# A change to a kernel

A Trainium2 kernel in raw Bass. Each change is traced through the code before it is run; then its result is given, and at the end why.

## The inputs

From the reference program:

~~~python
kernel_name = 'mk_prb_d4_jaxref_r8_4963f0'
~~~

The reference program's inputs, by name, type and shape:

~~~text
L0_attn_hidden_states: float32 [2, 2048, 128]
L0_attn_in_proj_w: float32 [128, 512]
L0_attn_conv_w: float32 [256, 4]
L0_attn_conv_b: float32 [256]
L0_attn_x_proj_w: float32 [256, 96]
L0_attn_dt_proj_w: float32 [64, 256]
L0_attn_dt_proj_b: float32 [256]
L0_attn_dt_ln_w: float32 [64]
L0_attn_b_ln_w: float32 [16]
L0_attn_c_ln_w: float32 [16]
L0_attn_A_log: float32 [256, 16]
L0_attn_D_skip: float32 [256]
L0_attn_out_proj_w: float32 [256, 128]
L0_attn_input_ln_w: float32 [128]
L0_attn_pre_moe_ln_w: float32 [128]
L0_attn_gate_w: float32 [128, 512]
L0_attn_up_w: float32 [128, 512]
L0_attn_down_w: float32 [512, 128]
L0_ffn_gate_w: float32 [32, 128]
L0_ffn_expert_gate: float32 [32, 64, 128]
L0_ffn_expert_up: float32 [32, 64, 128]
L0_ffn_expert_down: float32 [32, 128, 64]
L0_ffn_shared_gate_w: float32 [64, 128]
L0_ffn_shared_up_w: float32 [64, 128]
L0_ffn_shared_down_w: float32 [128, 64]
L1_attn_attention_mask: int32 [4, 512]
L1_attn_Wk: float32 [128, 128]
L1_attn_bk: float32 [128]
L1_attn_Wka: float32 [128, 128]
L1_attn_bka: float32 [128]
L1_attn_Wv: float32 [128, 128]
L1_attn_bv: float32 [128]
L1_attn_gamma: float32 [128]
L1_attn_beta: float32 [128]
L1_ffn_router_w: float32 [128, 4]
L1_ffn_router_b: float32 [4]
L1_ffn_load_balancer: float32 [4]
L1_ffn_sw_w1: float32 [128, 512]
L1_ffn_sw_w3: float32 [128, 512]
L1_ffn_sw_w2: float32 [512, 128]
L1_ffn_me_eq_w: float32 [128, 128]
L1_ffn_me_eq_b: float32 [128]
L1_ffn_me_wv: float32 [128, 128]
L1_ffn_me_bv: float32 [128]
L1_ffn_me_wo: float32 [128, 128]
L1_ffn_me_bo: float32 [128]
L1_ffn_me_c1w: float32 [128, 256]
L1_ffn_me_c1b: float32 [256]
L1_ffn_me_c2w: float32 [256, 128]
L1_ffn_me_c2b: float32 [128]
L1_ffn_ce_syn_w: float32 [128, 128]
L1_ffn_ce_syn_b: float32 [128]
L1_ffn_ce_wv: float32 [128, 128]
L1_ffn_ce_bv: float32 [128]
L1_ffn_ce_wo: float32 [128, 128]
L1_ffn_ce_bo: float32 [128]
L1_ffn_ce_n1g: float32 [128]
L1_ffn_ce_n1b: float32 [128]
L1_ffn_ce_f1w: float32 [128, 256]
L1_ffn_ce_f1b: float32 [256]
L1_ffn_ce_f2w: float32 [256, 128]
L1_ffn_ce_f2b: float32 [128]
L1_ffn_ce_n2g: float32 [128]
L1_ffn_ce_n2b: float32 [128]
L1_ffn_ce_gen_w: float32 [128, 128]
L1_ffn_ce_gen_b: float32 [128]
L1_ffn_ml_w1: float32 [128, 512]
L1_ffn_ml_b1: float32 [512]
L1_ffn_ml_w2: float32 [512, 128]
L1_ffn_ml_b2: float32 [128]
L2_attn_qkv_w: float32 [384, 128]
L2_attn_proj_w: float32 [128, 128]
L2_attn_proj_b: float32 [128]
L2_attn_curvature: float32 [1, 4, 1, 1]
L2_ffn_weight: float32 [128, 128]
L3_attn_Wq: float32 [128, 128]
L3_attn_bq: float32 [128]
L3_attn_Wk: float32 [128, 128]
L3_attn_bk: float32 [128]
L3_attn_Wv: float32 [128, 128]
L3_attn_bv: float32 [128]
L3_attn_Wo: float32 [128, 128]
L3_attn_bo: float32 [128]
L3_ffn_Wq: float32 [128, 512]
L3_ffn_Wkv: float32 [128, 1024]
L3_ffn_Ws: float32 [128, 8]
L3_ffn_Wo: float32 [8, 64, 128]
L3_ffn_bo: float32 [8, 128]
~~~

## The kernel

This version passes the check below. Parts that the changes do not touch are left out, as marked.

~~~python
from contextlib import ExitStack, contextmanager
import numpy as np
import concourse.bass as bass
from concourse import mybir
F32 = mybir.dt.float32
BF16 = mybir.dt.bfloat16
ALU = mybir.AluOpType
ACT = mybir.ActivationFunctionType
AX = mybir.AxisListType
B, S, D = 2, 2048, 128
T = B * S
CH = 512
NC = T // CH
CPB = S // CH
NT = T // 128
# ... lines 16 to 19 left out
        self.at, n = {}, 0
# ... lines 21 to 72 left out
    def ps(self, name, shape, dt=F32):
        return self.stack.enter_context(self.nc.psum_tensor(f"{self.name}_{name}", shape, dt))
    def sem(self, name):
        self.sems.append(self.nc.alloc_semaphore(f"{self.name}_{name}"))
        return self.sems[-1]
def wait(eng, sem, value, alone=None):
    eng.wait_ge(sem, value)
    if alone is not None:
        eng.sem_inc(alone, 1)
class Steps:
    def __init__(self, eng, sem):
        self.eng, self.sem, self.base, self.k = eng, sem, 0, 0
# ... lines 85 to 111 left out
        ps = sc.ps("ps", [128, NC * CH])
# ... lines 113 to 155 left out
def linear(nc, name, jobs):
    with Scope(nc, name) as sc:
        ps = sc.ps("ps", [128, NC * CH])
        ready, act_done, dve_done = sc.sem("ready"), sc.sem("act_done"), sc.sem("dve_done")
        counts = {"act": 0, "dve": 0}
        before = []
# ... lines 162 to 167 left out
        def place(job, b, k):
# ... lines 169 to 213 left out
def expert_blocks(nc, name, src, blocks, weights, dst, resid, bias=None):
# ... lines 215 to 217 left out
    with Scope(nc, name) as sc:
# ... lines 219 to 224 left out
        with nc.Block() as block:
            @block.tensor
            def _(pe):
# ... lines 228 to 233 left out
                with pe.Fori(0, NC) as c:
                    for j, blk in enumerate(blocks):
# ... lines 236 to 238 left out
                        if blk.get("up") is not None:
                            last = pe.matmul(u_ps[0:m[j], j % 2, :], blk["up"], cols(src, c), start=True, stop=True)
                        if blk.get("sel") is not None:
                            last = pe.matmul(w_ps[0:m[j], j % 2, :], blk["sel"], cols(weights, c), start=True, stop=True)
# ... lines 243 to 340 left out
def selective_scan(nc, dt, xs, zs, bc, bc_sel, A, D_skip, ident):
    NSEG = S // SEG
    with Scope(nc, "scan") as sc:
# ... lines 344 to 354 left out
        alone, pool_waits = sc.sem("dve_waits"), sc.sem("pool_waits")
# ... lines 356 to 506 left out
def router_logits(pe, ps, src, w, n, biases=None, ones=None):
    for t in range(NT):
        out = ps[:, t * n:(t + 1) * n]
        last = not biases
        mm = pe.matmul(out, src[:, t * 128:(t + 1) * 128], w, start=True, stop=last)
# ... lines 512 to 528 left out
        ps = sc.ps("ps", [128, T], BF16)
# ... lines 530 to 551 left out
def route_groups(nc, src, router, tri, w):
    groups, kept, k = 8, 4, 8
    with Scope(nc, "route0") as sc:
        score, work = sc.sb("score", [128, NT, NE0]), sc.sb("work", [128, NT, NE0])
# ... lines 556 to 558 left out
        ps = sc.ps("ps", [128, NT * NE0])
        own, logits_ready, scored = sc.sem("dve_step"), sc.sem("logits_ready"), sc.sem("scored")
# ... lines 561 to 623 left out
def route_softmax(nc, src, router, biases, ones_row, tri, w):
    with Scope(nc, "route1") as sc:
# ... lines 626 to 628 left out
        ps = sc.ps("ps", [128, NT * NE1])
        own, logits_ready, shifted, exped = sc.sem("dve_step"), sc.sem("logits_ready"), sc.sem("shifted"), sc.sem("exped")
# ... lines 631 to 698 left out
        ps = sc.ps("ps", [128, 8, CH])
# ... lines 700 to 721 left out
def four_experts(nc, x, xn, C, W, sel, ident_b):
    with Scope(nc, "l1f") as sc:
# ... lines 724 to 728 left out
        def part(name, j):
# ... lines 730 to 748 left out
def token_major(nc, name, src, w, n, dst):
    per = CH // n
    with Scope(nc, name) as sc:
        ps = sc.ps("ps", [128, NT * n])
        made, copied = sc.sem("made"), sc.sem("copied")
# ... lines 754 to 766 left out
def head_inputs(nc, xn, W, cos, sin, jobs):
# ... lines 768 to 771 left out
    with Scope(nc, "hi") as sc:
# ... lines 773 to 779 left out
        def part(tile, n, q):
            j, c = steps_of[n]
            return tile[:, j, q, c * CH:(c + 1) * CH]
        def slot(k, eng_steps):
# ... lines 784 to 786 left out
        with nc.Block() as block:
            @block.tensor
            def _(pe):
                def project(n):
                    j, c = steps_of[n]
                    if n >= 2:
                        pe.wait_ge(rotated, n - 1)
                    pe.matmul(a_ps[:, n % 2, :], jobs[j]["w"], cols(xn, c), start=True, stop=True)
                    pe.matmul(t_ps[:, n % 2, :], jobs[j]["ws"], cols(xn, c), start=True, stop=True).then_inc(projected, 1)
# ... lines 796 to 803 left out
            def _(act):
# ... lines 805 to 821 left out
                def mids(n):
                    act.wait_ge(rested, n + 1)
                    act.activation(part(parts, n, 1), rest[:, n % 4, :], ACT.Copy).then_inc(mid, 1)
                    act.wait_ge(t_rested, n + 1)
                    act.activation(part(t_parts, n, 1), t_rest[:, n % 4, :], ACT.Copy).then_inc(t_mid, 1)
# ... lines 827 to 829 left out
            def _(dve):
# ... lines 831 to 853 left out
                def rests(n):
# ... lines 855 to 857 left out
                    dve.tensor_tensor(rest[:, n % 4, :], a[:, n % 4, :], part(parts, n, 0), ALU.subtract).then_inc(rested, 1)
                def lows(n):
                    dve.wait_ge(mid, n + 1)
                    dve.tensor_tensor(part(parts, n, 2), rest[:, n % 4, :], part(parts, n, 1), ALU.subtract).then_inc(low, 1)
# ... lines 862 to 864 left out
            def _(pool):
                def rests(n):
# ... lines 867 to 869 left out
                    pool.tensor_tensor(t_rest[:, n % 4, :], time[:, n % 4, :], part(t_parts, n, 0), ALU.subtract).then_inc(t_rested, 1)
                def lows(n):
                    pool.wait_ge(t_mid, n + 1)
                    pool.tensor_tensor(part(t_parts, n, 2), t_rest[:, n % 4, :], part(t_parts, n, 1), ALU.subtract).then_inc(t_low, 1)
# ... lines 874 to 890 left out
        ps = sc.ps("ps", [128, 3, 2, 128], BF16)
# ... lines 892 to 922 left out
def load_stacks(sp, q_dst, k_dst, qd, kd, head, b, sem, rows=HD, at=0):
# ... lines 924 to 928 left out
def row_extremes(nc, name, loads, rows, heads, m, op, mask, ident_b):
    with Scope(nc, name) as sc:
        q, k = sc.sb("q", [64 + rows, 2, S], BF16), sc.sb("k", [64 + rows, 2, S], BF16)
        mt = sc.sb("mt", [128, 2, ST])
        ps = sc.ps("ps", [128, 2, S])
        loaded = [sc.sem("loaded0"), sc.sem("loaded1")]
        scored, reduced, kept, alone = sc.sem("scored"), sc.sem("reduced"), sc.sem("kept"), sc.sem("dve_waits")
        n_dma = [0]
        pairs = heads // 2
        with nc.Block() as block:
            @block.sync
            def _(sp):
                with sp.Fori(0, B) as b:
                    with sp.Fori(0, pairs) as hp:
                        for p in range(2):
                            sp.wait_ge(scored, ((b * pairs + hp) * 2 + (p + 1 - 2)) * ST + 2 * ST)
# ... lines 945 to 947 left out
            def _(pe):
                pe.sem_inc(scored, 2 * ST)
                with pe.Fori(0, B * pairs) as hp:
                    for p in range(2):
                        pe.wait_ge(loaded[p], (hp + 1) * (16 * n_dma[0]))
                        for i in range(ST):
                            pe.wait_ge(reduced, (hp * 2 + p) * ST + (i + 1))
                            n = (i + 1) * 128
                            for o in range(0, n, CH):
                                w = min(CH, n - o)
                                diagonal = o + w == n
                                half = slice(64 * (o // CH % 2), 64 * (o // CH % 2) + rows)
# ... lines 960 to 963 left out
                            mm.then_inc(scored, 1)
            @block.vector
            def _(dve):
                dve.sem_inc(reduced, 2)
                with dve.Fori(0, B * pairs) as hp:
                    for p in range(2):
                        for i in range(ST):
                            dve.wait_ge(scored, (hp * 2 + p) * ST + (i + 1 + 2 * ST))
                            n = (i + 1) * 128
                            dve.tensor_reduce(mt[:, p, i:i + 1], ps[:, i % 2, 0:n], AX.X, op).then_inc(reduced, 1)
                        wait(dve, reduced, (hp * 2 + p) * ST + (ST + 2), alone)
                        dve.tensor_copy(m[:, bass.ds((hp * 2 + p) * ST, ST)], mt[:, p, :]).then_inc(kept, 1)
                        wait(dve, kept, hp * 2 + (p + 1), alone)
STEPS = [(qc, st, 128 * max(st - 4 * qc, 0)) for qc in range(CPB) for st in range(4 * qc + 4)]
def causal_pass(nc, name, loads, rows, pairs, head0, values, o_dram, z_dram, mask_b, ident_b, chain=None):
    nh = 2 * len(STEPS)
    SP_RING, P_RING = 3, 4
    with Scope(nc, name) as sc:
        q, k = sc.sb("q", [64 + rows, 2, S], BF16), sc.sb("k", [64 + rows, 2, S], BF16)
        vq = sc.sb("vq", [128, ST, 4, 32])
        P = sc.sb("P", [128, P_RING, 2, CH])
        o_sb = sc.sb("o_sb", [128, S])
        s_ps, o_ps = sc.ps("s_ps", [128, SP_RING, 2, CH]), sc.ps("o_ps", [128, CH])
        loaded, v_ready = sc.sem("loaded"), sc.sem("v_ready")
        scored, exped, summed = sc.sem("scored"), sc.sem("exped"), sc.sem("summed")
        o_copied, o_stored, pool_step = sc.sem("o_copied"), sc.sem("o_stored"), sc.sem("pool_step")
        alone, sp_waits = sc.sem("pool_waits"), sc.sem("sp_waits")
        n_dma = [0]
        ch = chain(sc, P, s_ps) if chain else None
        with nc.Block() as block:
            @block.sync
            def _(sp):
                with sp.Fori(0, pairs) as hp:
# ... lines 997 to 1003 left out
                    wait(sp, o_copied, hp * CPB + (CPB + 1), sp_waits)
# ... lines 1005 to 1011 left out
            def _(pool):
                pool.memset(vq[:, :, :, :], 1.0).then_inc(pool_step, 1)
                pool.wait_ge(pool_step, 1)
                with pool.Fori(0, pairs) as hp:
                    wait(pool, summed, (hp + 1) * nh, alone)
# ... lines 1017 to 1020 left out
            def _(pe):
                pe.sem_inc(summed, nh)
                def score(hp, n):
                    qc, st, lo = STEPS[n // 2]
                    slot = n % SP_RING
                    pe.wait_ge(ch["freed"] if ch else exped, hp * nh + (n + 1 if n >= SP_RING else SP_RING))
                    diagonal = st >= 4 * qc
                    for v in range(2):
                        at = slice(64 * v, 64 * v + rows)
                        mm = pe.matmul(s_ps[:, slot, v, lo:CH], k[at, n % 2, st * 128:(st + 1) * 128],
                                       q[at, n % 2, qc * CH + lo:(qc + 1) * CH], start=True, stop=not diagonal)
                    if diagonal:
                        for v in range(2):
                            mm = pe.matmul(s_ps[:, slot, v, lo:lo + 128], ident_b, mask_b, start=False, stop=True)
                    mm.then_inc(scored, 1)
                def weigh(hp, n):
                    qc, st, lo = STEPS[n // 2]
                    pe.wait_ge(exped, hp * nh + (n + 1 + SP_RING))
                    if st == 0:
                        pe.wait_ge(o_copied, hp * CPB + (qc + 1))
                    for v in range(2):
                        j = 2 * (n % 2) + v
                        mm = pe.matmul(o_ps[32 * j:32 * j + 32, lo:CH], vq[:, st, j, :], P[:, n % P_RING, v, lo:CH],
                                       start=(st == 0), stop=(st == 4 * qc + 3))
                    mm.then_inc(summed, 1)
# ... lines 1046 to 1059 left out
            def _(act):
# ... lines 1061 to 1063 left out
                act.sem_inc(exped, SP_RING)
                with act.Fori(0, pairs) as hp:
                    for n in range(nh):
                        lo = STEPS[n // 2][2]
                        act.wait_ge(scored, hp * nh + (n + 1))
                        act.wait_ge(summed, hp * nh + (n + 1 - P_RING + nh))
                        act.activation(P[:, n % P_RING, :, lo:CH], s_ps[:, n % SP_RING, :, lo:CH], ACT.Exp).then_inc(exped, 1)
            @block.vector
            def _(dve):
                dve.sem_inc(o_copied, 1)
                with dve.Fori(0, pairs) as hp:
                    def collect(qc):
                        dve.wait_ge(summed, hp * nh + (sum(2 * (4 * c + 4) for c in range(qc + 1)) + nh))
# ... lines 1077 to 1131 left out
def hyperbolic(nc, C, W, qd, kd, qtd, ktd, m_hyp, values, o_dram, z_dram, io, ident_b, masks):
# ... lines 1133 to 1137 left out
    with Scope(nc, "hyp") as sc:
# ... lines 1139 to 1155 left out
        def chain(sc2, P, s_ps):
# ... lines 1157 to 1161 left out
            clipped, rooted, added, logged, shifted = (sc2.sem(n) for n in ("clipped", "rooted", "added", "logged", "shifted"))
            cosh_done, scaled = sc2.sem("arccosh"), sc2.sem("scaled")
            own_a, exp_raw = sc2.sem("act_step"), sc2.sem("exp_raw")
            RING = 3
# ... lines 1166 to 1169 left out
            def pe_part(pe, hp, s_ps):
                for qc in range(CPB):
                    for half in range(2):
                        n = qc * 2 + half
                        if n == 0:
                            pe.wait_ge(freed, hp * (2 * len(STEPS)) + RING)
                        if n >= RING:
                            pe.wait_ge(m_done, hp * 8 + (n - RING + 1))
# ... lines 1178 to 1182 left out
            def dve_part(dve, hp, nh, scored, exped, collect):
                for n in range(8):
                    dve.wait_ge(spread, hp * 8 + (n + 1))
                    dve.tensor_copy(mb[:, n // 2, 2 * (n % 2):2 * (n % 2) + 2, :], s_ps[:, n % RING, :, :]).then_inc(m_done, 1)
                dve.wait_ge(m_done, hp * 8 + 8)
                def clip(n):
                    lo = STEPS[n // 2][2]
                    dve.wait_ge(scored, hp * nh + (n + 1))
                    dve.wait_ge(exp_raw, hp * nh + (n + 1))
                    dve.tensor_scalar(a[:, n % 4, :, lo:], s_ps[:, n % RING, :, lo:], least, None, ALU.max).then_inc(freed, 1)
                    dve.wait_ge(freed, hp * nh + (n + 1 + RING))
# ... lines 1194 to 1205 left out
                def shift(n):
                    qc, _, lo = STEPS[n // 2]
                    half = n % 2
                    dve.wait_ge(logged, hp * nh + (n + 1))
                    dve.tensor_tensor(u[:, n % 4, :, lo:], u[:, n % 4, :, lo:], mb[:, qc, 2 * half:2 * half + 2, lo:],
                                      ALU.subtract).then_inc(shifted, 1)
                def hide(n):
                    qc, st, lo = STEPS[n // 2]
                    dve.wait_ge(exp_raw, hp * nh + (n + 5))
                    if st >= 4 * qc:
                        keep = masks["seen"].unsqueeze(1).to_broadcast([128, 2, 128])
                        dve.tensor_tensor(P[:, n % 4, :, lo:lo + 128], P[:, n % 4, :, lo:lo + 128], keep, ALU.mult).then_inc(exped, 1)
                    else:
                        dve.sem_inc(exped, 1)
# ... lines 1220 to 1235 left out
            def act_part(act, pairs, nh, scored, exped, summed):
                act.sem_inc(exped, RING)
                act.sem_inc(freed, RING)
# ... lines 1239 to 1251 left out
                def score(hp, n):
                    lo = STEPS[n // 2][2]
                    at = u[:, n % 4, :, lo:]
                    act.wait_ge(scaled, hp * nh + (n + 1))
                    steps(act.activation(at, at, ACT.Ln))
                    act.activation(at, at, ACT.Exp, scale=-1.0).then_inc(logged, 1)
                def exps(hp, n):
                    lo = STEPS[n // 2][2]
                    act.wait_ge(shifted, hp * nh + (n + 1))
                    act.wait_ge(summed, hp * nh + (n + 1 - 4 + nh))
                    act.activation(P[:, n % 4, :, lo:], u[:, n % 4, :, lo:], ACT.Exp).then_inc(exp_raw, 1)
# ... lines 1263 to 1276 left out
def column_softmax_sums(nc, qd, kd, r_dram):
    NHD, G, RING, E_RING, LAG = B * 16, 8, 3, 12, 10
    HALF = S // 2
    rows = NP * HD
    FIRST, LOOP = 2, 6
    N_LOOP = (NHD - FIRST) // LOOP
    with Scope(nc, "cs") as sc:
        q, k = sc.sb("q", [128, 2, S], BF16), sc.sb("k", [128, 2, S], BF16)
        E = sc.sb("E", [128, E_RING, 2, HALF])
        neg, z = sc.sb("neg", [128, 2, G, 2]), sc.sb("z", [128, 2, G, 2])
# ... lines 1287 to 1289 left out
        s_ps, r_ps = sc.ps("s_ps", [128, RING, HALF]), sc.ps("r_ps", [128, 2, CH])
        loaded, r_stored = [sc.sem("loaded0"), sc.sem("loaded1")], [sc.sem("r_stored0"), sc.sem("r_stored1")]
        scored, maxed, exped = sc.sem("scored"), sc.sem("maxed"), sc.sem("exped")
        gap_ready, gap_exped, w_ready = sc.sem("gap_ready"), sc.sem("gap_exped"), sc.sem("w_ready")
        summed, r_copied, own, cleared = sc.sem("summed"), sc.sem("r_copied"), sc.sem("dve_step"), sc.sem("cleared")
        sp_waits, alone = sc.sem("sp_waits"), sc.sem("dve_waits")
        n_dma = 4 * NP
        class Segment:
# ... lines 1298 to 1305 left out
            def slot(self, t, ring, per_tile=1):
# ... lines 1307 to 1311 left out
        with nc.Block() as block:
            @block.sync
            def _(sp):
                def get(it, p):
                    head = it * 2 + p
                    for base in (0, 64):
                        for slot in range(NP):
                            at = slice(base + slot * HD, base + (slot + 1) * HD)
                            for dst, src, stack in ((q, qd, Q_STACK), (k, kd, K_STACK)):
                                sp.dma_start(dst[at, p, :], src[stack[slot], :, bass.ds(head, 1), :].rearrange("x e n -> x (e n)"))\
# ... lines 1322 to 1329 left out
                with sp.Fori(0, NHD // 2 - 1) as it:
                    for p in range(2):
                        wait(sp, scored, (it * 2 + (p + 1)) * (2 * ST), sp_waits)
# ... lines 1333 to 1339 left out
            def _(pe):
                def score(seg, t, h):
                    p, i, u = (t // ST) % 2, t % ST, 2 * t + h
                    if i == 0 and h == 0:
                        pe.wait_ge(loaded[p], seg.count(8 * n_dma, (t // ST // 2 + 1) * 16 * n_dma))
                    pe.wait_ge(exped, seg.count(2 * ST, u + 1))
                    for c in range(2):
                        half = slice(64 * c, 64 * c + 64)
                        at = slice((2 * h + c) * CH, (2 * h + c + 1) * CH)
                        mm = pe.matmul(s_ps[:, seg.slot(u, RING, 2), c * CH:(c + 1) * CH], k[half, p, i * 128:(i + 1) * 128],
                                       q[half, p, at], start=True, stop=True)
                    mm.then_inc(scored, 1)
                def add_up(seg, t):
# ... lines 1353 to 1356 left out
                    for a in range(4):
                        weight = w[:, g, t % G, a // 2:a // 2 + 1].to_broadcast([128, 32])
                        mm = pe.matmul(r_ps[32 * a:32 * a + 32, t // ST % 2, :], weight,
                                       E[:, seg.slot(t, E_RING), a // 2, (a % 2) * CH:(a % 2 + 1) * CH],
                                       start=(i == 0), stop=(i == ST - 1))
                    mm.then_inc(summed, 1)
                def emit(seg):
                    for t in seg.tiles():
                        score(seg, t, 0)
                        score(seg, t, 1)
# ... lines 1367 to 1369 left out
                last = Segment(N_LOOP - 1, LOOP)
                for t in range(LOOP * ST - LAG, LOOP * ST):
                    add_up(last, t)
            @block.scalar
            def _(act):
                def emit(seg):
                    for t in seg.tiles():
# ... lines 1377 to 1379 left out
                        for h in range(2):
                            u = 2 * t + h
                            act.wait_ge(maxed, seg.count(2 * ST, u + 1))
                            act.activation(E[:, seg.slot(t, E_RING), h, :], s_ps[:, seg.slot(u, RING, 2), :], ACT.Exp,
                                           bias=neg[:, g, j, h:h + 1], accum_out=z[:, g, j, h:h + 1]).then_inc(exped, 1)
# ... lines 1385 to 1389 left out
            def _(dve):
                dve.memset(q[:, :, :], 0.0).then_inc(cleared, 1)
                dve.memset(k[:, :, :], 0.0).then_inc(cleared, 1)
                dve.sem_inc(exped, RING)
# ... lines 1394 to 1397 left out
                def gaps(seg, t):
                    g = (t // G) % 2
                    steps(dve.tensor_reduce(low[:, :, 0], neg[:, g, :, :], AX.X, ALU.min))
                    if seg.it is not None or t >= G:
                        dve.wait_ge(w_ready, seg.count(ST // G, t // G))
                    dve.tensor_tensor(gap[:, :, :], low[:, :, :].to_broadcast([128, G, 2]), neg[:, g, :, :],
                                      ALU.subtract).then_inc(gap_ready, 1)
                def weights(seg, t):
                    g = (t // G) % 2
                    dve.wait_ge(gap_exped, seg.count(ST // G, t // G + 1))
                    steps(dve.tensor_tensor(z[:, g, :, :], z[:, g, :, :], gap[:, :, :], ALU.mult))
                    steps(dve.tensor_reduce(total[:, :, 0], z[:, g, :, :], AX.X, ALU.add))
                    steps(dve.reciprocal(total[:, :, :], total[:, :, :]))
                    if seg.it is not None or t >= 2 * G:
                        dve.wait_ge(summed, seg.count(ST, t // G * G - G))
                    dve.tensor_tensor(w[:, g, :, :], gap[:, :, :], total[:, :, :].to_broadcast([128, G, 2]),
                                      ALU.mult).then_inc(w_ready, 1)
# ... lines 1415 to 1419 left out
                def emit(seg):
                    groups = seg.n * (ST // G)
                    def done():
                        for t in seg.tiles():
                            for h in range(2):
                                u, j, g = 2 * t + h, t % G, (t // G) % 2
                                dve.wait_ge(scored, seg.count(2 * ST, u + 1))
                                dve.tensor_reduce(neg[:, g, j, h:h + 1], s_ps[:, seg.slot(u, RING, 2), :], AX.X, ALU.max,
                                                  negate=True).then_inc(maxed, 1)
                                if j == G - 1 and h == 1:
                                    wait(dve, maxed, seg.count(2 * ST, u + 1), alone)
                                    gaps(seg, t)
                                if j == 1 and h == 0 and (seg.it is not None or t >= G):
                                    weights(seg, t - G)
# ... lines 1434 to 1444 left out
                last = Segment(N_LOOP - 1, LOOP)
                weights(last, LOOP * ST - 1)
                collect(last, LOOP - 1)
def embed_attention(nc, x, xn, C, W, io):
    with Scope(nc, "l3a") as sc:
# ... lines 1450 to 1456 left out
        project_parts(nc, "l3p", xn, [
            (W["W" + n], 1.0, W["b" + n], [(q, g, dram[q, :, :, c, :]) for q in range(3) for c, g in enumerate(groups)])
# ... lines 1459 to 1463 left out
        load(nc, "load_r", [(r[c * HD:(c + 1) * HD, :].rearrange("x (e t) -> x e t", t=128),
                             spread[c].unsqueeze(0).to_broadcast([HD, NT, 128])) for c in range(16)])
        small(nc, "vr", [("dve", lambda e: e.tensor_tensor(a[:, :], a[:, :], r[:, :], ALU.mult))])
        linear(nc, "l3o", [dict(terms=[(W["Wo"], a)], dst=x, by="dve", bias=W["bo"], add=x)])
def route_top3(nc, src, router, tri, s):
    with Scope(nc, "route3") as sc:
        sel, rank = sc.sb("sel", [128, NT, NH3]), sc.sb("rank", [128, NT, NH3])
        gt, eq = (sc.sb(n, [128, NT, NH3, NH3]) for n in ("gt", "eq"))
        ps = sc.ps("ps", [128, NT * NH3])
        own, logits_ready, scored = sc.sem("dve_step"), sc.sem("logits_ready"), sc.sem("scored")
        with nc.Block() as block:
# ... lines 1475 to 1478 left out
            def _(act):
                act.wait_ge(logits_ready, 1)
                act.activation(s.rearrange("p t e -> p (t e)"), ps[:, :], ACT.Sigmoid).then_inc(scored, 1)
            @block.vector
            def _(dve):
                steps = Steps(dve, own)
                dve.wait_ge(scored, 1)
                top_mask(dve, steps, s, sel[:, :, :], TOP3, NH3, tri, gt[:, :, :, :], eq[:, :, :, :], rank[:, :, :])
                steps(dve.tensor_tensor(s, s, sel[:, :, :], ALU.mult))
def start_output(nc, x, s, bo, ident, acc):
    with Scope(nc, "start") as sc:
        sT = sc.sb("sT", [NH3, 2, 4, 128])
        s_ps, a_ps = sc.ps("s_ps", [128, 2, CH]), sc.ps("a_ps", [128, 2, 4, 128])
        turned, turned_sb, added, copied = sc.sem("turned"), sc.sem("turned_sb"), sc.sem("added"), sc.sem("copied")
        with nc.Block() as block:
            @block.tensor
            def _(pe):
                for q in range(NT // 4):
                    if q >= 2:
                        pe.wait_ge(turned_sb, q - 1)
                    for t in range(4):
                        mm = pe.transpose(s_ps[0:NH3, q % 2, t * 128:(t + 1) * 128], s[:, 4 * q + t, :], ident)
                    mm.then_inc(turned, 1)
                    pe.wait_ge(turned_sb, q + 1)
                    if q >= 2:
                        pe.wait_ge(copied, q - 1)
                    for t in range(4):
                        tile = 4 * q + t
                        pe.matmul(a_ps[:, q % 2, t, :], x[:, tile * 128:(tile + 1) * 128], ident, start=True, stop=False)
                        mm = pe.matmul(a_ps[:, q % 2, t, :], sT[:, q % 2, t, :], bo, start=False, stop=True)
                    mm.then_inc(added, 1)
            @block.vector
            def _(dve):
                for q in range(NT // 4):
                    dve.wait_ge(turned, q + 1)
                    if q >= 2:
                        dve.wait_ge(added, q - 1)
                    dve.tensor_copy(sT[:, q % 2, :, :].rearrange("p t n -> p (t n)"), s_ps[0:NH3, q % 2, :]).then_inc(turned_sb, 1)
# ... lines 1517 to 1523 stand in the diff
        v = sc.sb("v", [128, 2, ST, DH3])
        P = sc.sb("P", [128, RING, 2, CH])
        mx, neg = sc.sb("mx", [128, 2, 4, 2]), sc.sb("neg", [128, 2, 4])
        lift = sc.sb("lift", [128, 2, CH])
        ones_f = sc.sb("ones_f", [128, 2])
# ... lines 1529 to 1546 stand in the diff
                emit(it, False, False)
            emit(NH3 - 1, False, True)
        def before(it, quad):
            return (it, quad - 1) if quad else (it - 1, QUADS - 1)
        with nc.Block() as block:
            @block.sync
            def _(sp):
                def get(it, p):
                    at = bass.ds(it * DH3, DH3)
                    for c in range(2):
                        for dst, src in ((q, qd), (k, kd)):
                            sp.dma_start(dst[half(c), p, :], src[at, p * S:(p + 1) * S]).then_inc(loaded[p], 16)
                    sp.dma_start(v[:, p, :, :].rearrange("p t d -> p (t d)"),
                                 vd[bass.ds(it, 1), :, p * ST * DH3:(p + 1) * ST * DH3].rearrange("h p n -> (h p) n")).then_inc(loaded[p], 16)
                get(0, 0)
                get(0, 1)
                with sp.Fori(0, NH3 - 1) as it:
                    for p in range(2):
                        wait(sp, weighed, it * N + (p + 1) * (N // 2), sp_waits)
# ... lines 1566 to 1590 stand in the diff
                    pe.wait_ge(exped, it * N + (g + 1))
                    if u == 0 and not (isinstance(it, int) and it * QUADS + quad == 0):
                        pe.wait_ge(o_copied, it * QUADS + quad)
                    for c in range(2):
                        mm = pe.matmul(o_ps[half(c), :], v[:, p, 2 * u + c, :], P[:, g % RING, c, :], start=(u == 0), stop=(u == UNITS - 1))
                    mm.then_inc(weighed, 1)
                def spread_maxima(it, quad):
                    pe.wait_ge(neg_ready, it * QUADS + (quad + 1))
# ... lines 1599 to 1606 stand in the diff
                        pe.wait_ge(y_added, it * QUADS + quad)
                    else:
                        pe.wait_ge(lifted, it * QUADS + (quad + 2))
                    pe.wait_ge(zs_ready, it * QUADS + (quad + 1))
                    for t in range(4):
                        mm = pe.matmul(x_ps[:, 2 * t:2 * t + 2], zs[:, quad % 2, t * 128:(t + 1) * 128], ones_f[:, :], start=True, stop=True)
                    mm.then_inc(z_ready, 1)
                def project(it, quad):
                    pe.wait_ge(z_read, it * QUADS + (quad + 1))
                    pe.wait_ge(o_copied, it * QUADS + (quad + 1))
                    for t in range(4):
                        mm = pe.matmul(x_ps[:, t * 128:(t + 1) * 128], o_sb[:, quad % 2, t * 128:(t + 1) * 128],
                                       wo2[:, bass.ds(it * 128, 128)], start=True, stop=True)
                    mm.then_inc(y_ready, 1)
# ... lines 1621 to 1658 stand in the diff
                    act.activation(lift[:, quad % 2, :], x_ps[:, :], ACT.Copy).then_inc(lifted, 1)
                def copy_o(it, quad):
                    act.wait_ge(weighed, it * N + (quad + 1) * UNITS)
                    if not (isinstance(it, int) and it * QUADS + quad < 2):
                        act.wait_ge(y_ready, it * QUADS + (quad - 1))
                    act.activation(o_sb[:, quad % 2, :], o_ps[:, :], ACT.Copy).then_inc(o_copied, 1)
                def emit(it, first, last):
                    if first:
# ... lines 1667 to 1676 stand in the diff
                heads(act, emit)
            @block.gpsimd
            def _(pool):
                def emit(it, first, last):
                    for g in range(N):
                        quad, u = g // UNITS, g % UNITS
                        if u == 0:
                            continue
                        pool.wait_ge(exped, it * N + (g + 1))
                        if u == 1:
                            if not (first and quad == 0):
                                wait(pool, zs_ready, it * QUADS + quad, pool_waits)
                            pool.tensor_tensor(psum[:, :, :], P[:, (g - 1) % RING, :, :], P[:, g % RING, :, :], ALU.add).then_inc(pooled, 2)
                        else:
                            wait(pool, pooled, it * N + g, pool_waits)
                            pool.tensor_tensor(psum[:, :, :], psum[:, :, :], P[:, g % RING, :, :], ALU.add).then_inc(pooled, 1)
                        if u == UNITS - 1:
                            if not (first and quad < 2):
                                pool.wait_ge(z_ready, it * QUADS + (quad - 1))
                            wait(pool, pooled, it * N + (g + 1), pool_waits)
                            pool.tensor_tensor(zs[:, quad % 2, :], psum[:, 0, :], psum[:, 1, :], ALU.add).then_inc(zs_ready, 1)
                heads(pool, emit)
            @block.vector
            def _(dve):
# ... lines 1701 to 1725 stand in the diff
                    wait(dve, z_read, it * QUADS + (quad + 1), alone)
                    p, first_tile = quad // CPB, (quad // CPB) * ST + (quad % CPB) * 4
                    steps(dve.tensor_tensor(w[:, quad % 2, :].unsqueeze(2), rz[:, :].unsqueeze(2),
                                            s[:, first_tile:first_tile + 4, bass.ds(it, 1)], ALU.mult))
                def add(it, quad):
                    dve.wait_ge(y_ready, it * QUADS + (quad + 1))
                    first_tile = (quad // CPB) * ST + (quad % CPB) * 4
                    for t in range(4):
                        tile = acc[:, first_tile + t, :]
# ... lines 1735 to 1762 stand in the diff
                def counted(it, first, last):
                    steps.base, steps.k = (0, 0) if first else (it * (PER_QUAD * QUADS) - 1, 0)
                    emit(it, first, last)
                heads(dve, counted)
def project_parts(nc, name, xn, jobs):
    n_stores = 16 * len(jobs[0][3])
    with Scope(nc, name) as sc:
        parts = sc.sb("parts", [128, 2, 3, T], BF16)
        rest = sc.sb("rest", [128, 4, CH])
        ps = sc.ps("ps", [128, 4, CH])
        made, high, rested, mid, low = (sc.sem(n) for n in ("made", "high", "rested", "mid", "low"))
        stored = [sc.sem("stored0"), sc.sem("stored1")]
        steps = [(j, c) for j in range(len(jobs)) for c in range(NC)]
        with nc.Block() as block:
            @block.tensor
            def _(pe):
                for n, (j, c) in enumerate(steps):
                    if n >= 4:
                        pe.wait_ge(rested, n - 3)
                    pe.matmul(ps[:, n % 4, :], jobs[j][0], cols(xn, c), start=True, stop=True).then_inc(made, 1)
            @block.scalar
            def _(act):
                def middle(n):
                    j, c = steps[n]
                    act.wait_ge(rested, n + 1)
                    act.activation(parts[:, j % 2, 1, c * CH:(c + 1) * CH], rest[:, n % 4, :], ACT.Copy).then_inc(mid, 1)
                for n, (j, c) in enumerate(steps):
                    if c == 0 and j >= 2:
                        act.wait_ge(stored[j % 2], n_stores * (j // 2))
                    act.wait_ge(made, n + 1)
# ... lines 1793 to 1799 left out
            def _(dve):
                def last(n):
# ... lines 1802 to 1805 left out
                for n, (j, c) in enumerate(steps):
# ... lines 1807 to 1813 left out
                    if n >= 2:
                        last(n - 2)
                last(len(steps) - 2)
                last(len(steps) - 1)
            @block.sync
            def _(sp):
                for j, (_, _, _, stores) in enumerate(jobs):
# ... lines 1821 to 1828 left out
def project_values(nc, xn, w, vd):
    G = 8
    with Scope(nc, "pv") as sc:
        V = sc.sb("V", [128, 2, NH3, G, DH3])
        ps = sc.ps("ps", [128, 4, CH])
        made, copied, stored = sc.sem("made"), sc.sem("copied"), [sc.sem("stored0"), sc.sem("stored1")]
        with nc.Block() as block:
            @block.tensor
            def _(pe):
                for t in range(NT):
                    if t >= 4:
                        pe.wait_ge(copied, t - 3)
                    pe.matmul(ps[:, t % 4, :], xn[:, t * 128:(t + 1) * 128], w, start=True, stop=True).then_inc(made, 1)
            @block.scalar
            def _(act):
                for t in range(NT):
# ... lines 1845 to 1847 left out
                    act.wait_ge(made, t + 1)
# ... lines 1849 to 1858 left out
def project_rows(nc, name, xn, jobs):
    steps = [(j, c) for j in range(len(jobs)) for c in range(NC)]
    with Scope(nc, name) as sc:
        out = sc.sb("out", [128, 2, T])
        ps = sc.ps("ps", [128, 4, CH])
        made, stored = sc.sem("made"), [sc.sem("stored0"), sc.sem("stored1")]
        copied = [sc.sem("act_copied"), sc.sem("dve_copied")]
        with nc.Block() as block:
            @block.tensor
            def _(pe):
                for n, (j, c) in enumerate(steps):
                    if n >= 4:
                        pe.wait_ge(copied[n % 2], n // 2 - 1)
                    pe.matmul(ps[:, n % 4, :], jobs[j][0], cols(xn, c), start=True, stop=True).then_inc(made, 1)
            def copies(eng, which, copy):
                for n, (j, c) in enumerate(steps):
                    if n % 2 == which:
                        if c // 2 == 0 and j >= 2:
                            eng.wait_ge(stored[j % 2], 16 * (j // 2))
                        eng.wait_ge(made, n + 1)
# ... lines 1879 to 1886 left out
            def _(sp):
                for j, (_, _, dram) in enumerate(jobs):
# ... lines 1889 to 1893 left out
def routed_attention(nc, x, xn, C, W, acc):
    with Scope(nc, "l3f") as sc:
# ... lines 1896 to 1903 left out
        start_output(nc, x, s, W["bo3"], C["ident"], acc)
        dense_attention(nc, qd, kd, vd.rearrange("h p t d -> h p (t d)"), s, W["wo2"], C["ident"], acc)
# ... lines 1906 to 2064 left out
~~~

## The check

Each version is built for the chip and then run in the instruction-level simulator with its race detector on. The run must end, and the outputs must be finite and agree with the reference within bounds. A version can fail by a data race, a semaphore race, a deadlock, NaN or inf, wrong values, a read of memory that it has not written, or a refusal by the build. The simulator fills memory that was never written with NaN and refuses most reads of bytes that still belong to an earlier tile.

## Change 1, to the kernel above

~~~diff
--- before.py
+++ after.py
@@ -1517,7 +1517,7 @@
                     dve.wait_ge(added, q + 1)
                     dve.tensor_copy(acc[:, 4 * q:4 * q + 4, :], a_ps[:, q % 2, :, :]).then_inc(copied, 1)
 def dense_attention(nc, qd, kd, vd, s, wo2, ident, acc):
-    QUADS, UNITS, AHEAD, NEXT, RING = 2 * CPB, 8, 12, 2, 8
+    QUADS, UNITS, AHEAD, NEXT, RING, SLOTS = 2 * CPB, 8, 12, 2, 8, 3
     N = QUADS * UNITS
     with Scope(nc, "da") as sc:
         q, k = sc.sb("q", [128, 2, S]), sc.sb("k", [128, 2, S])
@@ -1529,18 +1529,30 @@
         psum, zs = sc.sb("psum", [128, 2, CH]), sc.sb("zs", [128, 2, CH])
         rz, w = sc.sb("rz", [128, 4]), sc.sb("w", [128, 2, 4])
         o_sb = sc.sb("o_sb", [128, 2, CH])
-        m_ps, s_ps = sc.ps("m_ps", [128, 2, CH]), sc.ps("s_ps", [128, 2, 2, CH])
+        s_ps = sc.ps("s_ps", [128, SLOTS, 2, CH])
         o_ps, x_ps = sc.ps("o_ps", [128, CH]), sc.ps("x_ps", [128, CH])
         loaded, cleared = [sc.sem("loaded0"), sc.sem("loaded1")], sc.sem("cleared")
-        max_scored, max_reduced = sc.sem("max_scored"), sc.sem("max_reduced")
         neg_ready, spread, lifted = sc.sem("neg_ready"), sc.sem("spread"), sc.sem("lifted")
-        scored, shifted, exped, weighed, pooled = sc.sem("scored"), sc.sem("shifted"), sc.sem("exped"), sc.sem("weighed"), sc.sem("pooled")
+        scored, taken, exped, weighed, pooled = sc.sem("scored"), sc.sem("taken"), sc.sem("exped"), sc.sem("weighed"), sc.sem("pooled")
         zs_ready, z_ready, z_read = sc.sem("zs_ready"), sc.sem("z_ready"), sc.sem("z_read")
         o_copied, y_ready, y_added = sc.sem("o_copied"), sc.sem("y_ready"), sc.sem("y_added")
         own, alone, sp_waits, pool_waits = sc.sem("dve_step"), sc.sem("dve_waits"), sc.sem("sp_waits"), sc.sem("pool_waits")
         N_DMA = 5
         def half(c):
             return slice(64 * c, 64 * c + 64)
+        def units(last):
+            every = [[("max", g + AHEAD), ("exp", g + NEXT), ("exp", g + NEXT + 1), ("max", g + AHEAD + 1)] for g in range(0, N, 2)]
+            return [[u for u in step if u[1] < N or not last] for step in every]
+        START = [("max", g) for g in range(AHEAD)] + [("exp", g) for g in range(NEXT)]
+        PER = sum(len(step) for step in units(False))
+        def made_by(it, last, unit):
+            place = {u: n for n, u in enumerate(u for step in units(last) for u in step)}
+            if unit in place:
+                return it * PER + (len(START) + place[unit] + 1)
+            if isinstance(it, int) and it == 0:
+                return START.index(unit) + 1
+            early = sum(units(False), []).index((unit[0], unit[1] + N))
+            return it * PER + (len(START) + early - PER + 1)
         def heads(eng, emit):
             emit(0, True, False)
             with eng.Fori(1, NH3 - 1) as it:
@@ -1566,25 +1578,22 @@
                         get(it + 1, p)
             @block.tensor
             def _(pe):
-                def maxima(it, g):
-                    p, quad, i, h = g // (N // 2), g // UNITS, g % UNITS // 2, g % 2
-                    if g % (N // 2) == 0:
+                def scores(it, n, kind, g, slot):
+                    it, g = (it, g) if g < N else (it + 1, g - N)
+                    p, quad = g // (N // 2), g // UNITS
+                    if kind == "max" and g % (N // 2) == 0:
                         pe.wait_ge(loaded[p], (it + 1) * (16 * N_DMA))
-                    if not (isinstance(it, int) and it * N + g == 0):
-                        pe.wait_ge(max_reduced, it * N + g)
-                    tile = (quad % CPB) * 4 + i
+                    if not (isinstance(n, int) and n < SLOTS):
+                        pe.wait_ge(taken, n - (SLOTS - 1))
                     for c in range(2):
-                        mm = pe.matmul(m_ps[:, c, :], q[half(c), p, tile * 128:(tile + 1) * 128],
-                                       k[half(c), p, (2 * h + c) * CH:(2 * h + c + 1) * CH], start=True, stop=True)
-                    mm.then_inc(max_scored, 1)
-                def score(it, g):
-                    p, quad, u = g // (N // 2), g // UNITS, g % UNITS
-                    if not (isinstance(it, int) and it * N + g < 2):
-                        pe.wait_ge(shifted, it * N + (g - 1))
-                    for c in range(2):
-                        kt = 2 * u + c
-                        mm = pe.matmul(s_ps[:, g % 2, c, :], k[half(c), p, kt * 128:(kt + 1) * 128],
-                                       q[half(c), p, (quad % CPB) * CH:(quad % CPB + 1) * CH], start=True, stop=True)
+                        if kind == "max":
+                            tile, part = (quad % CPB) * 4 + g % UNITS // 2, 2 * (g % 2) + c
+                            mm = pe.matmul(s_ps[:, slot, c, :], q[half(c), p, tile * 128:(tile + 1) * 128],
+                                           k[half(c), p, part * CH:(part + 1) * CH], start=True, stop=True)
+                        else:
+                            kt = 2 * (g % UNITS) + c
+                            mm = pe.matmul(s_ps[:, slot, c, :], k[half(c), p, kt * 128:(kt + 1) * 128],
+                                           q[half(c), p, (quad % CPB) * CH:(quad % CPB + 1) * CH], start=True, stop=True)
                     mm.then_inc(scored, 1)
                 def weigh(it, g):
                     p, quad, u = g // (N // 2), g // UNITS, g % UNITS
@@ -1599,8 +1608,7 @@
                     if not (isinstance(it, int) and it * QUADS + quad < 2):
                         pe.wait_ge(y_added, it * QUADS + (quad - 1))
                     for t in range(4):
-                        mm = pe.matmul(x_ps[:, t * 128:(t + 1) * 128], neg[:, quad % 2, t:t + 1].to_broadcast([128, 128]), ident,
-                                       start=True, stop=True)
+                        mm = pe.transpose(x_ps[:, t * 128:(t + 1) * 128], neg[:, quad % 2, t:t + 1].to_broadcast([128, 128]), ident)
                     mm.then_inc(spread, 1)
                 def z_sums(it, quad, last=False):
                     if last:
@@ -1621,38 +1629,34 @@
                 def emit(it, first, last):
                     if first:
                         pe.wait_ge(cleared, 1)
-                        for g in range(AHEAD):
-                            maxima(it, g)
-                            if g == UNITS - 1:
+                        for n, (kind, g) in enumerate(START):
+                            if (kind, g) == ("exp", 0):
                                 spread_maxima(it, 0)
-                        for g in range(NEXT):
-                            score(it, g)
-                    for g in range(N):
+                            scores(it, n, kind, g, n % SLOTS)
+                    n = 0
+                    for g, step in zip(range(0, N, 2), units(last)):
                         quad, u = g // UNITS, g % UNITS
                         lag = not (first and quad == 0)
-                        if u == 5 and not (last and quad == QUADS - 1):
+                        for kind, unit in step:
+                            late = 1 if n < 2 else 0
+                            scores(it, it * PER + (len(START) + n + late), kind, unit, n % SLOTS)
+                            n += 1
+                        weigh(it, g)
+                        weigh(it, g + 1)
+                        if u == 0 and lag:
+                            z_sums(*before(it, quad))
+                        if u == 2 and lag:
+                            project(*before(it, quad))
+                        if u == 4 and not (last and quad == QUADS - 1):
                             spread_maxima(*((it, quad + 1) if quad + 1 < QUADS else (it + 1, 0)))
-                        if g + AHEAD < N:
-                            maxima(it, g + AHEAD)
-                        elif not last:
-                            maxima(it + 1, g + AHEAD - N)
-                        if g + NEXT < N:
-                            score(it, g + NEXT)
-                        elif not last:
-                            score(it + 1, g + NEXT - N)
-                        if u == 1 and lag:
-                            z_sums(*before(it, quad))
-                        if u == 3 and lag:
-                            project(*before(it, quad))
-                        weigh(it, g)
                     if last:
                         z_sums(it, QUADS - 1, True)
                         project(it, QUADS - 1)
                 heads(pe, emit)
             @block.scalar
             def _(act):
-                def exp(it, g):
-                    act.wait_ge(shifted, it * N + (g + 1))
+                def exp(it, last, g):
+                    act.wait_ge(taken, made_by(it, last, ("exp", g)))
                     act.activation(P[:, g % RING, :, :], P[:, g % RING, :, :], ACT.Exp).then_inc(exped, 1)
                 def copy_lift(it, quad):
                     act.wait_ge(spread, it * QUADS + (quad + 1))
@@ -1667,10 +1671,10 @@
                         copy_lift(it, 0)
                     for g in range(N):
                         quad, u = g // UNITS, g % UNITS
-                        exp(it, g)
+                        exp(it, last, g)
                         if u == 1 and not (first and quad == 0):
                             copy_o(*before(it, quad))
-                        if u == 6 and not (last and quad == QUADS - 1):
+                        if u == 7 and not (last and quad == QUADS - 1):
                             copy_lift(*((it, quad + 1) if quad + 1 < QUADS else (it + 1, 0)))
                     if last:
                         copy_o(it, QUADS - 1)
@@ -1701,25 +1705,25 @@
                 dve.memset(ones_f[:, :], 1.0).then_inc(cleared, 1)
                 steps = Steps(dve, own)
                 PER_QUAD = 1
-                def maxima(it, g):
-                    dve.wait_ge(max_scored, it * N + (g + 1))
-                    dve.tensor_reduce(mx[:, g // UNITS % 2, g % UNITS // 2, g % 2:g % 2 + 1], m_ps[:, :, :].rearrange("p c n -> p (c n)"), AX.X, ALU.max,
-                                      negate=True).then_inc(max_reduced, 1)
-                def join(it, quad):
-                    wait(dve, max_reduced, it * N + (quad + 1) * UNITS, alone)
+                def maxima(it, g, made, slot):
+                    dve.wait_ge(scored, made)
+                    dve.tensor_reduce(mx[:, g // UNITS % 2, g % UNITS // 2, g % 2:g % 2 + 1], s_ps[:, slot, :, :].rearrange("p c n -> p (c n)"),
+                                      AX.X, ALU.max, negate=True).then_inc(taken, 1)
+                def join(it, quad, made):
+                    wait(dve, taken, made, alone)
                     if not (isinstance(it, int) and it * QUADS + quad < 2):
                         dve.wait_ge(spread, it * QUADS + (quad - 1))
                     dve.tensor_reduce(neg[:, quad % 2, :], mx[:, quad % 2, :, :], AX.X, ALU.min).then_inc(neg_ready, 1)
-                def shift(it, g):
+                def shift(it, g, made, slot):
                     quad = g // UNITS
-                    dve.wait_ge(scored, it * N + (g + 1))
+                    dve.wait_ge(scored, made)
                     if g % UNITS == 0:
                         dve.wait_ge(lifted, it * QUADS + (quad + 1))
                     if not (isinstance(it, int) and it * N + g < RING):
                         dve.wait_ge(weighed, it * N + (g - RING + 1))
                         dve.wait_ge(pooled, it * N + (g - RING + 1))
-                    dve.tensor_tensor(P[:, g % RING, :, :], s_ps[:, g % 2, :, :], lift[:, quad % 2, :].unsqueeze(1).to_broadcast([128, 2, CH]),
-                                      ALU.add).then_inc(shifted, 1)
+                    dve.tensor_tensor(P[:, g % RING, :, :], s_ps[:, slot, :, :], lift[:, quad % 2, :].unsqueeze(1).to_broadcast([128, 2, CH]),
+                                      ALU.add).then_inc(taken, 1)
                 def weights(it, quad):
                     dve.wait_ge(z_ready, it * QUADS + (quad + 1))
                     dve.reciprocal(rz[:, :], x_ps[:, 0:8:2]).then_inc(z_read, 1)
@@ -1735,28 +1739,28 @@
                         ins = dve.scalar_tensor_tensor(out=tile, in0=x_ps[:, t * 128:(t + 1) * 128], scalar=w[:, quad % 2, t:t + 1], in1=tile,
                                                        op0=ALU.mult, op1=ALU.add)
                     ins.then_inc(y_added, 1)
+                def take(it, kind, g, made, slot):
+                    it, g = (it, g) if g < N else (it + 1, g - N)
+                    if kind == "max":
+                        maxima(it, g, made, slot)
+                        if g % UNITS == UNITS - 1:
+                            join(it, g // UNITS, made)
+                    else:
+                        shift(it, g, made, slot)
                 def emit(it, first, last):
                     if first:
-                        for g in range(AHEAD):
-                            maxima(it, g)
-                            if g == UNITS - 1:
-                                join(it, 0)
-                        for g in range(NEXT):
-                            shift(it, g)
-                    for g in range(N):
+                        for n, (kind, g) in enumerate(START):
+                            take(it, kind, g, n + 1, n % SLOTS)
+                    n = 0
+                    for g, step in zip(range(0, N, 2), units(last)):
                         quad, u = g // UNITS, g % UNITS
-                        at, m = (it, g + AHEAD) if g + AHEAD < N else (it + 1, g + AHEAD - N)
-                        if not last or g + AHEAD < N:
-                            maxima(at, m)
-                            if m % UNITS == UNITS - 1:
-                                join(at, m // UNITS)
-                        if not last or g + NEXT < N:
-                            shift(*((it, g + NEXT) if g + NEXT < N else (it + 1, g + NEXT - N)))
-                        if not (first and quad == 0):
-                            if u == 2:
-                                weights(*before(it, quad))
-                            if u == 4:
-                                add(*before(it, quad))
+                        if u == 2 and not (first and quad == 0):
+                            weights(*before(it, quad))
+                        if u == 4 and not (first and quad == 0):
+                            add(*before(it, quad))
+                        for kind, unit in step:
+                            take(it, kind, unit, it * PER + (len(START) + n + 1), n % SLOTS)
+                            n += 1
                     if last:
                         weights(it, QUADS - 1)
                         add(it, QUADS - 1)
~~~

### Trace

1. Hunks in order.
 - Constants: adds `SLOTS = 3`.
 - Allocation: `m_ps` and the old `s_ps` become `s_ps [128, 3, 2, CH]`. The semaphores `max_scored`, `max_reduced` and `shifted` give way to a merged `scored` and a new `taken`.
 - Helpers `units`, `START`, `PER` and `made_by` are added.
 - TensorE: `scores` replaces `maxima` and `score`; `spread_maxima` uses `pe.transpose`; the loop now goes by steps of two units, with `late`.
 - ScalarE: `exp` waits on `taken`; `copy_lift` moves from u 6 to u 7.
 - VectorE: `maxima` and `shift` take `made` and `slot`, `join` takes `made`; `take` is new; `weights` and `add` come before the takes.

2. Space. `m_ps` was 2 banks, the old `s_ps` 4, `o_ps` and `x_ps` 1 each, 8 in all. Now it is 6 + 1 + 1 = 8. The Trainium skill's PSUM page gives 8 banks of 2 KiB, and `CH` fp32 is one bank, so each matmul output stays in one bank. The count closes it.

3. Counts. CPB = 4, so QUADS = 8 and N = 64. Each of the 32 steps has 4 units, so PER = 128; START has 14 units. Step g = 0 is max 12, exp 2, exp 3, max 13. Step g = 62 is max 74, exp 64, exp 65, max 75. Each max and exp unit appears once across the iterations, since the first units of an iteration come from START or from the previous tail.

4. Does slot reuse wait for the right reader? The loop uses `n % SLOTS` with n restarting at 0, although START ends at position 13 in slot 1. Position 14 (n = 0) takes slot 0, last used by position 12, so it needs `taken` >= 13. With late = 1 the call passes 15 and waits for 15 - 2 = 13. Position 15 takes slot 1, last used by 13, and needs 14; 16 - 2 = 14. Position 16 takes slot 2, last used by 11, and needs 12; it waits for 14. Position 17 takes slot 0, last used by 14, needs 15 and waits for 15. These are exact or stricter.

5. The same at the loop boundary. n = 125, 126, 127 use slots 2, 0, 1. The next iteration's n = 0 uses slot 0, whose reader is two positions back; n = 1 is likewise two back; n = 2 uses slot 2, five back before the boundary. `late = 1 if n < 2` covers exactly these. VectorE uses the same `n % SLOTS`, so both sides name the same slot. START uses positions 0 to 13 modulo 3 on both sides. No unordered access or bank conflict remains on `s_ps`.

6. Do the VectorE waits match? TensorE increments `scored` once per unit, in list order. VectorE waits for `n + 1` in START and `it * PER + (len(START) + n + 1)` after. In the last iteration `units(True)` drops units >= N on both engines, and n counts the filtered list on both. `taken` rises only in `maxima` and `shift`, once per unit, so one engine alone meets each wait.

7. `made_by`. For exp 2 at it = 0: place 1, value 14 + 1 + 1 = 16; the order is START 14, max 12 = 15, exp 2 = 16. For exp 0 at it = 0: START index 12, value 13. For exp 0 at it = 1: `early` for exp 64 is 31 * 4 + 1 = 125, giving 128 + 14 + 125 - 128 + 1 = 140. Its position in iteration 0 is 14 + 125, so the count is 140. In the last iteration exp 63 has a place in the filtered list, in agreement with the VectorE count.

8. START as a chain. TensorE runs max 0 to 11, then `spread_maxima(it, 0)`, which needs `neg_ready` >= 1. VectorE joins after max 7 and needs nothing from `lifted` until shift 0. ScalarE copies the lift, TensorE issues exp 0 and 1, and VectorE shifts. It closes.

9. Could the new order deadlock over the lift? Quad 1's maxima 8 to 15 end in step g = 2, where join follows. TensorE spreads at g = 4, after weigh 4 and 5. ScalarE does `copy_lift` after exp 7, whose shift is in step 4. VectorE first needs `lifted` >= 2 at shift 8 in step 6. TensorE step 6 ends its scores needing only max 18 taken, which precedes shift 8; weigh 6 and 7 need exp 6 and 7. No cycle. At the iteration edge, maxima 64 to 71 end in step 58, spread is at 60, lift is after exp 63 (shifted in step 60), and shift 64 is in step 62.

10. Could `weights` or `add` before the takes block TensorE? In quad 1, VectorE at g = 10 waits for `z_ready`, produced at TensorE step 8 after weigh 8 and 9. Exp 8 and 9 were shifted in step 6, `o_copied` follows exp 9, and `zs_ready` follows exp 7. None needs VectorE step 10. `add` at g = 12 needs `project` from TensorE step 10, which needs step 10's last score (max 22 taken, after `weights`), and exps 10 and 11 from step 8. TensorE step 12 then needs max 24 taken, after `add`; `add` needs nothing from step 12. No cycle.

11. `x_ps` users in quad q: z_sums (after `lifted`), project (after `z_read`), then `spread_maxima` for q + 1, waiting `y_added >= it * QUADS + quad - 1` with its own quad = q + 1, that is q. That count is reached by the add of q - 1, the last reader. For quad 1 the wait is skipped, but lift 0 was read before shift 0, whose exp TensorE waited on in `weigh`.

12. P ring: shift g waits `weighed` and `pooled` >= g - 7. In step g TensorE has already issued weigh up to g - 1, while shift g + 3 needs only g - 4. GpSimd's second unit of a pair needs exps already made. It closes.

13. Reload of `q`, `k`: `get(it + 1, 0)` waits `weighed` at 32. Weigh 31 follows all scores of step 30, whose units are max 42, 43 and exp 32, 33, all of the other half. The TensorE page states that matmuls complete in program order, so every earlier read is finished. Max 64 in step 52 waits `loaded[0]` at the next count, triggered long before.

14. `mx` and `join`: `wait(dve, taken, made, alone)` with made the count of the quad's last max, so all eight reductions have landed. The first write to the same `mx` half is max 16 in step 4; its `scored` follows TensorE's wait on `neg_ready`, hence join 0.

15. Transpose operand: `neg` broadcast is [128, 128] fp32, out is fp32, and `ident` serves the fp32 `s` in `start_output` the same way. The TensorE page gives `out = in.T @ identity`, equal to the old matmul. The next z_sums starts with `start=True`, so leftover bits do not matter. One open point is the builder accepting the zero-step input in transpose mode; the column kernel already feeds broadcast weights as a stationary operand.

16. One small residue: `n - (SLOTS - 1)` subtracts an integer from a loop expression; the printed code elsewhere adds negative constants, such as `it * N + (g - RING + 1)`. No printed line makes this a fault.

17. Weighing: no fault found. The riskiest new access is the write of slot 0 or 1 at an iteration's first two units, closed by `late = 1 if n < 2 else 0` with `pe.wait_ge(taken, n - (SLOTS - 1))`. Forecast: it passes.

Verdict before the run: it passes the check (chance of passing: 85 in 100).

### Result

The version passed the check. It also gave the right result on a Trainium2 chip.

## Why change 1 passed

A near version deadlocked:

~~~text
DeadlockException: Deadlock detected!
simulate(): machine quiescent with 33 timeline(s) still parked — deadlock:
  core 0 I-22520: parked on SemWait { wait: SyncWait { sync_type: semaphore, id: 129, ant_name: Some("da_exped"), wait_mode: sem_ge_imm, wait_value: Some(504), wait_reg: None }, receive_overhead_ns: 29 }
  core 0 I-23257: parked on SemWait { wait: SyncWait { sync_type: semaphore, id: 128, ant_name: Some("da_taken"), wait_mode: sem_ge_imm, wait_value: Some(1017), wait_reg: None }, receive_overhead_ns: 8 }
[cut]
~~~

From that version to this one:

~~~diff
--- before.py
+++ after.py
@@ -1546,11 +1546,12 @@
         START = [("max", g) for g in range(AHEAD)] + [("exp", g) for g in range(NEXT)]
         PER = sum(len(step) for step in units(False))
-        PLACE = {u: n for n, u in enumerate(u for step in units(False) for u in step)}
-        def made_by(it, kind, g):
-            if (kind, g) in PLACE:
-                return it * PER + (len(START) + PLACE[kind, g] + 1)
+        def made_by(it, last, unit):
+            place = {u: n for n, u in enumerate(u for step in units(last) for u in step)}
+            if unit in place:
+                return it * PER + (len(START) + place[unit] + 1)
             if isinstance(it, int) and it == 0:
-                return START.index((kind, g)) + 1
-            return it * PER + (len(START) + PLACE[kind, g + N] - PER + 1)
+                return START.index(unit) + 1
+            early = sum(units(False), []).index((unit[0], unit[1] + N))
+            return it * PER + (len(START) + early - PER + 1)
         def heads(eng, emit):
             emit(0, True, False)
@@ -1655,6 +1656,6 @@
             @block.scalar
             def _(act):
-                def exp(it, g):
-                    act.wait_ge(taken, made_by(it, "exp", g))
+                def exp(it, last, g):
+                    act.wait_ge(taken, made_by(it, last, ("exp", g)))
                     act.activation(P[:, g % RING, :, :], P[:, g % RING, :, :], ACT.Exp).then_inc(exped, 1)
                 def copy_lift(it, quad):
@@ -1671,5 +1672,5 @@
                     for g in range(N):
                         quad, u = g // UNITS, g % UNITS
-                        exp(it, g)
+                        exp(it, last, g)
                         if u == 1 and not (first and quad == 0):
                             copy_o(*before(it, quad))
~~~

The easiest break is the count ScalarE waits for in the last iteration. `units(True)` drops units at or above N, so `taken` rises fewer times there. `made_by` builds `place` from `units(last)`, the same list VectorE walks, so wait and count agree.

The near version always used `units(False)`. Its message fits the last iteration: 504 = 7 * 64 + 56, so g = 55 with it = 7. The unfiltered place of exp 55 is 26 * 4 + 2 = 106, giving 896 + 14 + 106 + 1 = 1017, the wait in the message. In step g = 52 the filtered list drops max 64 and max 65, so the place is 105 and the true count 1016.

Count 1017 comes from shift 56. That shift first waits `dve.wait_ge(lifted, it * QUADS + (quad + 1))`, and that lift is copied by `if u == 7`, after exp 55 on ScalarE. So exp 55 waits for shift 56, and shift 56 for exp 55. The parked wait on `da_exped` 504 is likely TensorE's `weigh` or GpSimd's sum of unit 55; the message does not name the engine. The wait on `lifted` is not in the printed part of the message. The rule, that a wait must not ask for an increment which itself depends on the waiter, comes from the code, and the message confirms the values.

The trace in hindsight. Step 7 decided it: it checked that exp 63 takes its place from the filtered list, "in agreement with the VectorE count". Steps 6 and 9 add the matching lists and the lift order. Step 16 overlooks that the printed code already subtracts from a loop expression, in `(it - 1, QUADS - 1)` of `before` and in `it * (PER_QUAD * QUADS) - 1`. The result settles step 15's open point, the zero-step transpose operand, and step 16's subtraction from a loop expression: both build and run, and the version was right on a chip. Only step 15's fp32 for `neg` and `s` rested on left-out lines, since the default dtype of `sc.sb` and the allocation of `s` are not printed.

To carry over. When one semaphore counts units of a merged schedule and the last iteration drops some, derive every waiter's count from the same filtered list the incrementing engine walks; then test each unit after a drop (here exp 55, not exp 54) against waits, such as the lift here, that depend on the waiter.
